# A change to a kernel

A Trainium2 kernel in raw Bass. Each change is traced through the code before it is run; then its result is given, and at the end why.

## The inputs

From the reference program:

~~~python
kernel_name = 'mk_flamingo_gated_d1_seqx_r8_5c7a4e'
~~~

The reference program's inputs, by name, type and shape:

~~~text
x: float32 [4, 256, 256]
ctx_512: float32 [4, 256, 64]
g_xattn: float32 [1]
g_ffn: float32 [1]
L0_xattn_Wq: float32 [64, 64]
L0_xattn_Wk: float32 [64, 64]
L0_xattn_gamma_raw: float32 []
L0_ffn_gate_w: float32 [8, 256]
L0_ffn_w_gate: float32 [8, 256, 176]
L0_ffn_w_up: float32 [8, 256, 176]
L0_ffn_w_down: float32 [8, 176, 256]
L0_ffn_sw_gate: float32 [256, 704]
L0_ffn_sw_up: float32 [256, 704]
L0_ffn_sw_down: float32 [704, 256]
L0_ffn_shared_gate_w: float32 [256, 1]
~~~

## The kernel

This version passes the check below. Parts that the changes do not touch are left out, as marked.

~~~python
from contextlib import ExitStack
import concourse.bass as bass
from concourse import mybir
ALU = mybir.AluOpType
ACT = mybir.ActivationFunctionType
F32 = mybir.dt.float32
F32R = mybir.dt.float32r
U32 = mybir.dt.uint32
P = 128
NB, NTOK, D, DC = 4, 256, 256, 64
KD = D // P
E, EI, SI = 8, 176, 704
MOE_CH = E * EI // P
CHUNKS = (E * EI + SI) // P
TAIL = E * EI + SI - CHUNKS * P
PAIRS = CHUNKS // 2
SLOTS = PAIRS + 1
TOPK = int(NTOK * 0.3)
ROUNDS = (TOPK + 7) // 8
EPS = 1e-5
CW = 10
TOPK_DONE = [1, 2, 3, 5, 7, 9, ROUNDS]
MADE_IN = {0: (), 1: (0,), 2: (1, 2)}
CB_WRITES = (MOE_CH + 1) // 2
BIG = 3.0e38
assert 2 * PAIRS == CHUNKS and TAIL == 64 and NTOK == 2 * P
PIECE = 1024
PIECES = []
# ... lines 29 to 31 left out
C_IOTA, C_HALF, C_SCAL, C_GW = P, P + 8, P + 9, P + 12
CONST = C_GW + KD * CW
WCOLS = PIECE * (len(PIECES) - 1) + 512
RING = 5
EARLY = 7
WARM_LOAD, WARM_COPY, WARM_TOPK, WARM_Y = 7, 3, 14, 7
def gu_at(chunk):
    n = PIECES.index(("tail", CHUNKS) if chunk == CHUNKS else ("gu", chunk - chunk % 2))
    return n, n * PIECE + (0 if chunk == CHUNKS else 512 * (chunk % 2))
def wd_at(chunk):
    n = PIECES.index(("tail", CHUNKS) if chunk == CHUNKS else ("wd", chunk - chunk % 4))
    return n, n * PIECE + (256 if chunk == CHUNKS else 256 * (chunk % 4))
def build(nc, x, qk_in, sel, const, wpack, out):
    x_v = x.rearrange("b (r p) d -> p (b r) d", p=P)
    out_v = out.rearrange("b (r p) d -> p (b r) d", p=P)
    NSLOT = NB * SLOTS
    with ExitStack() as ctx:
        def sb(name, shape, dt=F32):
            return ctx.enter_context(nc.sbuf_tensor(name, shape, dt))
        def sem(name):
            return ctx.enter_context(nc.semaphore(name))
        def bank(name):
            return ctx.enter_context(nc.psum_tensor(name, [P, 512], F32))
        gate_ps = [bank("gate0"), bank("gate1")]
        up_ps = [bank("up0"), bank("up1")]
        cb_ps = bank("cb")
        down_ps = [bank("down0"), bank("down1")]
        misc_ps = bank("misc")
        xs = sb("xs", [P, 2 * NB, D])
# ... lines 61 to 66 left out
        ident = const_sb[:, 0:P]
# ... lines 68 to 71 left out
        idle = sb("idle", [P, 512], mybir.dt.bfloat16)
        tscal = sb("tscal", [P, 3])
        coef = sb("coef", [P, 4])
        c_res, c_adj, c_ffn = coef[:, 1:2], coef[:, 2:3], tscal[:, 1:2]
        gw = sb("gw", [P, KD, 2 * CW], F32R)
        sel_raw = sb("sel_raw", [2 * CW, MOE_CH * P])
        sel_r = sb("sel_r", [2 * CW, MOE_CH * P], F32R)
        shared_w = sb("shared_w", [P, NB, 2])
        raw = sb("raw", [P, RING, PIECE])
        w_hi = sb("w_hi", [P, WCOLS], F32R)
# ... lines 82 to 101 left out
        tdz = sb("tdz", [P, 2, 2])
        wts = sb("wts", [P, 2, 3])
        pick = sb("pick", [P, 2, 2, E])
        comb = sb("comb", [P, 2, CW])
        comb_split = sb("comb_split", [P, 2, 2 * CW], F32R)
        cT = sb("cT", [2 * CW, NB * NTOK], F32R)
        act_in = sb("act_in", [P, 1])
        act_out = sb("act_out", [P, 1])
        silu_sb = sb("silu_sb", [P, 2, 512])
        h32 = sb("h32", [P, 2, 512])
        h_hi = sb("h_hi", [P, 3, 512], F32R)
        h_lo = sb("h_lo", [P, 3, 512], F32R)
        qk0_in, ctx_in, sel_in, const_in = (sem(n) for n in ("qk0_in", "ctx_in", "sel_in", "const_in"))
        x_in = [sem(f"x_in{b}") for b in range(NB)]
        raw_in = [sem(f"raw_in{s}") for s in range(RING)]
        out_sent = sem("out_sent")
        qk_ready, sim_ready, adjT_ready, yT_ready, logit_ready, cT_ready = (sem(n) for n in (
            "qk_ready", "sim_ready", "adjT_ready", "yT_ready", "logit_ready", "cT_ready"))
        gu_ready, cb_ready, down_done = sem("gu_ready"), sem("cb_ready"), sem("down_done")
        tscal_done, q_copied, sim_copied, tanh_done, th1_done, base_done, sel_done = (sem(n) for n in (
            "tscal_done", "q_copied", "sim_copied", "tanh_done", "th1_done", "base_done", "sel_done"))
        yhi_done, tdz_done, cT_copied, silu_done, hhi_done, whi_done = (sem(n) for n in (
            "yhi_done", "tdz_done", "cT_copied", "silu_done", "hhi_done", "whi_done"))
        zeroed, xstat_step, mv1_done, topk_step, adj_done, x2a_done, x2_done = (sem(n) for n in (
            "zeroed", "xstat_step", "mv1_done", "topk_step", "adj_done", "x2a_done", "x2_done"))
        stat2_step, mv2_done, y_done, ylo_done, route_step, dz_done, comb_done = (sem(n) for n in (
            "stat2_step", "mv2_done", "y_done", "ylo_done", "route_step", "dz_done", "comb_done"))
        t2_done, hid_done, moe_added, out_done, k_copied, shared_done = (sem(n) for n in (
            "t2_done", "hid_done", "moe_added", "out_done", "k_copied", "shared_done"))
# ... lines 131 to 135 left out
        def sim_bank(b, r):
            if b == 0:
                return (misc_ps, down_ps[1])[r][:, 0:NTOK]
            return (down_ps[1] if b == 1 else cb_ps)[:, r * NTOK:(r + 1) * NTOK]
        def yT_bank(b, k):
            return down_ps[0][:, 0:NTOK] if b == 0 and k == 1 else misc_ps[:, k * NTOK:(k + 1) * NTOK]
        def halves_of_y(b, k):
            return 1 + k if b == 0 else b + 2
        def qk_bank(b):
            return (up_ps[1], gate_ps[0], gate_ps[1], up_ps[0])[b]
        def hidden_made(eng, s):
            if s % SLOTS < CB_WRITES:
                eng.wait_ge(hid_done, s // SLOTS * CB_WRITES + s % SLOTS + 1)
            else:
                eng.wait_ge(t2_done, s + 1)
        block = ctx.enter_context(nc.Block())
        @block.sync
        def _(sp):
            first = 2 * DC + NTOK
            sp.dma_start(qk_sb[:, 0:first], qk_in[:, 0:first]).then_inc(qk0_in, 16)
            sp.dma_start(xs[:, 0:2, :], x_v[:, 0:2, :]).then_inc(x_in[0], 16)
            for n in range(len(PIECES)):
                if n >= RING:
                    sp.wait_ge(wlo_done, n - RING + 1)
                w = min(PIECE, WCOLS - n * PIECE)
                sp.dma_start(raw[:, n % RING, 0:w], wpack[:, n * PIECE:n * PIECE + w]).then_inc(raw_in[n % RING], 16)
                if n == 0:
                    sp.dma_start(qk_sb[:, first:], qk_in[:, first:]).then_inc(ctx_in, 16)
                if 1 <= n < NB:
                    b = n
                    sp.dma_start(xs[:, 2 * b:2 * b + 2, :], x_v[:, 2 * b:2 * b + 2, :]).then_inc(x_in[b], 16)
            for i in range(2 * NB):
                sp.wait_ge(out_done, i + 1)
                sp.dma_start(out_v[:, i, :], xs[:, i, :]).then_inc(out_sent, 16)
            sp.wait_ge(out_sent, 16 * 2 * NB)
        @block.tensor
        def _(pe):
            def query_key(b, ps):
                pe.matmul(ps[:, 0:NTOK], w_qk, ctxT[:, b * NTOK:(b + 1) * NTOK],
                          start=True, stop=True).then_inc(qk_ready, 1)
            def similarity(b):
                pe.wait_ge(q_copied, b + 1)
                pe.wait_ge(k_copied, b + 1)
                for r in range(2):
                    i = 2 * b + r
                    pe.matmul(sim_bank(b, r), qT[:, i * P:(i + 1) * P], kT[:, b * NTOK:(b + 1) * NTOK],
                              start=True, stop=True).then_inc(sim_ready, 1)
# ... lines 183 to 189 left out
            def transpose_y(b):
                for r in range(2):
                    pe.wait_ge(y_done, 2 * b + r + 1)
                    for k in range(KD):
                        half = pe.transpose(yT_bank(b, k)[:, r * P:(r + 1) * P], y[:, r, k * P:(k + 1) * P], ident)
                        if r == 1:
                            half.then_inc(yT_ready, 1)
            def logits(b):
# ... lines 198 to 200 left out
                for r in range(2):
                    for k in range(KD):
# ... lines 203 to 206 left out
                        last = pe.matmul(misc_ps[:, base:base + CW], yT_lo[:, b, at], gw[:, k, 0:CW],
                                         start=False, stop=(k == KD - 1), skip_group_check=True)
                last.then_inc(logit_ready, 1)
            def transpose_comb(b):
                pe.wait_ge(comb_done, b + 1)
                for r in range(2):
                    last = pe.transpose(misc_ps[0:2 * CW, r * P:(r + 1) * P], comb_split[:, r, :].bitcast(F32), ident)
                last.then_inc(cT_ready, 1)
            def gate_up(s, between=None):
                g, m = s // SLOTS, s % SLOTS
                if s >= 2:
                    pe.wait_ge(silu_done, s - 1)
                    pe.wait_ge(t2_done, s - 1)
                chunks = (2 * m, 2 * m + 1) if m < PAIRS else (CHUNKS,)
                for q, c in enumerate(chunks):
                    n, col = gu_at(c)
                    if g == 0:
                        pe.wait_ge(whi_done, n + 1)
                        pe.wait_ge(wlo_done, n + 1)
                    banks = (gate_ps, up_ps) if m < PAIRS else (gate_ps,)
                    for y_part, made, parts in ((yT_hi, yhi_done, (w_hi, w_lo)), (yT_lo, ylo_done, (w_hi,))):
                        for half, dst in enumerate(banks):
                            for k in range(KD):
                                if m == 0 and q == 0 and half == 0:
                                    pe.wait_ge(made, halves_of_y(g, k))
                                wk = slice(col + (half * KD + k) * P, col + (half * KD + k + 1) * P)
                                for w in parts:
                                    last = pe.matmul(dst[s % 2][:, q * NTOK:(q + 1) * NTOK], w[:, wk],
                                                     y_part[:, g, k * NTOK:(k + 1) * NTOK],
                                                     start=(y_part is yT_hi and k == 0 and w is w_hi),
                                                     stop=(y_part is yT_lo and k == KD - 1))
                    if q == 0 and between is not None:
                        between()
                last.then_inc(gu_ready, 1)
            def spread_c(s):
                g, m = s // SLOTS, s % SLOTS
                if m >= CB_WRITES:
                    return
                if m == 0:
                    pe.wait_ge(cT_copied, g + 1)
                    pe.wait_ge(sel_done, 1)
                if s >= 1:
                    pe.wait_ge(hid_done, g * CB_WRITES + m)
                if m == 0 and 1 <= g < NB - 1:
                    pe.wait_ge(sim_copied, 2 * (g + 2))
                for j in range(2 * m, min(2 * m + 2, MOE_CH)):
                    q = j % 2
                    last = pe.matmul(cb_ps[:, q * NTOK:(q + 1) * NTOK], sel_r[:, j * P:(j + 1) * P],
                                     cT[:, g * NTOK:(g + 1) * NTOK], start=True, stop=True)
                last.then_inc(cb_ready, 1)
            def down(s):
                g, m = s // SLOTS, s % SLOTS
                pe.wait_ge(hhi_done, s + 1)
                if m == 0 and g >= 1:
                    pe.wait_ge(moe_added, g)
                if m == MOE_CH // 2 and g >= 1:
                    pe.wait_ge(out_done, 2 * g)
                if s == MOE_CH // 2:
                    pe.wait_ge(sim_copied, 4)
                chunks = (2 * m, 2 * m + 1) if m < PAIRS else (CHUNKS,)
                if g == 0:
                    pe.wait_ge(whi_done, wd_at(chunks[-1])[0] + 1)
                    pe.wait_ge(wlo_done, wd_at(chunks[-1])[0] + 1)
                for h, parts in ((h_hi, (w_hi, w_lo)), (h_lo, (w_hi,))):
                    if h is h_lo:
                        pe.wait_ge(hlo_done, s + 1)
                    for q, c in enumerate(chunks):
                        rows = slice(0, P) if c < CHUNKS else slice(P - TAIL, P)
                        wc = slice(wd_at(c)[1], wd_at(c)[1] + D)
                        for r in range(2):
                            for w in parts:
                                last = pe.matmul(down_ps[c >= MOE_CH][:, r * D:(r + 1) * D],
                                                 h[rows, s % 3, q * NTOK + r * P:q * NTOK + (r + 1) * P], w[rows, wc],
                                                 start=(c in (0, MOE_CH) and r == 0 and h is h_hi and w is w_hi),
                                                 stop=(c in (MOE_CH - 1, CHUNKS) and h is h_lo),
                                                 skip_group_check=True)
                last.then_inc(down_done, 1)
            def keep_warm(n):
                for _ in range(n):
                    pe.matmul(cb_ps[:, :], idle[:, 0:P], idle[:, :], start=True, stop=True)
            pe.wait_ge(zeroed, 1)
            keep_warm(WARM_LOAD)
            pe.wait_ge(qk0_in, 16)
            query_key(0, qk_bank(0))
            keep_warm(WARM_COPY)
            similarity(0)
            pe.wait_ge(topk_step, 4 * (ROUNDS - 4))
            keep_warm(WARM_TOPK)
            pe.wait_ge(const_in, 16)
            transpose_adj(0)
            pe.wait_ge(ctx_in, 16)
            for b in range(1, NB):
                query_key(b, qk_bank(b))
# ... lines 300 to 302 left out
            transpose_y(0)
            pe.wait_ge(q_copied, NB)
            pe.wait_ge(k_copied, NB)
            for s in range(NSLOT):
                g, m = s // SLOTS, s % SLOTS
                gate_up(s, between={0: lambda: logits(g), 1: lambda: transpose_comb(g)}.get(m))
                if m in (1, 2):
                    spread_c(s - 1)
                if m == 8 and g + 1 < NB:
                    transpose_y(g + 1)
                if s >= 2:
                    down(s - 2)
                if m >= 2:
                    spread_c(s)
                if m == 6 and g + 2 < NB:
                    pe.wait_ge(hid_done, (g + 1) * CB_WRITES)
                    similarity(g + 2)
                if m == 6 and g + 1 < NB:
                    pe.wait_ge(cT_copied, g + 1)
                    transpose_adj(g + 1)
            down(NSLOT - 2)
            down(NSLOT - 1)
        @block.scalar
        def _(act):
            def weights_hi(n):
                w = min(PIECE, WCOLS - n * PIECE)
                act.wait_ge(raw_in[n % RING], 16 * (n // RING + 1))
                act.activation(w_hi[:, n * PIECE:n * PIECE + w], raw[:, n % RING, 0:w], ACT.Copy).then_inc(whi_done, 1)
            def copy_q(b):
                act.wait_ge(qk_ready, b + 1)
                act.activation(qT[:, b * NTOK:(b + 1) * NTOK], qk_bank(b)[0:DC, 0:NTOK], ACT.Copy).then_inc(q_copied, 1)
            def copy_k(b):
                act.activation(kT[:, b * NTOK:(b + 1) * NTOK], qk_bank(b)[DC:2 * DC, 0:NTOK], ACT.Copy).then_inc(k_copied, 1)
            def copy_sim(b):
                if b >= 1:
                    act.wait_ge(adj_done, 2 * b)
                for r in range(2):
                    act.wait_ge(sim_ready, 2 * b + 2)
                    if b == 0:
                        act.wait_ge(topk_step, 3 + r)
                    act.activation(sim[:, r, :], sim_bank(b, r), ACT.Copy).then_inc(sim_copied, 1)
            def tanh_sim(b):
                act.wait_ge(sim_copied, 2 * b + 2)
                act.activation(th1[:, :, :], sim[:, :, :], ACT.Tanh, scale=1.0 / 32).then_inc(tanh_done, 1)
                act.wait_ge(tanh_done, b + 1)
                act.activation(th1[:, :, :], th1[:, :, :], ACT.Copy, bias=1.0).then_inc(th1_done, 1)
            def residual_base(b):
                act.wait_ge(ln1_done, b + 1)
                for r in range(2):
                    act.activation(xs[:, 2 * b + r, :], xs[:, 2 * b + r, :], ACT.Identity,
                                   bias=ln1[:, b, 3, r:r + 1], scale=ln1[:, b, 2, r:r + 1]).then_inc(base_done, 1)
            def split_y(b):
                if b == 0:
                    for k in range(KD):
                        act.wait_ge(yT_ready, k + 1)
                        act.activation(yT_hi[:, 0, k * NTOK:(k + 1) * NTOK], yT_bank(0, k), ACT.Copy).then_inc(yhi_done, 1)
                else:
                    act.wait_ge(yT_ready, KD * (b + 1))
                    act.activation(yT_hi[:, b, :], misc_ps[:, :], ACT.Copy).then_inc(yhi_done, 1)
            def copy_cT(b):
                act.wait_ge(cT_ready, b + 1)
                act.activation(cT[:, b * NTOK:(b + 1) * NTOK], misc_ps[0:2 * CW, 0:NTOK], ACT.Copy).then_inc(cT_copied, 1)
            def silu(s):
                act.wait_ge(gu_ready, s + 1)
                if s >= 2:
                    act.wait_ge(t2_done, s - 1)
                if s % SLOTS < PAIRS:
                    act.activation(silu_sb[:, s % 2, :], gate_ps[s % 2][:, :], ACT.Silu).then_inc(silu_done, 1)
                else:
                    act.activation(silu_sb[P - TAIL:P, s % 2, 0:NTOK], gate_ps[s % 2][0:TAIL, 0:NTOK],
                                   ACT.Silu).then_inc(silu_done, 1)
            def hidden_hi(s):
                hidden_made(act, s)
                if s >= 3:
                    act.wait_ge(down_done, s - 2)
                rows, cols = (slice(0, P), 512) if s % SLOTS < PAIRS else (slice(P - TAIL, P), NTOK)
                act.activation(h_hi[rows, s % 3, 0:cols], h32[rows, s % 2, 0:cols], ACT.Copy).then_inc(hhi_done, 1)
            act.wait_ge(zeroed, 2)
            act.activation(act_out[:, :], act_in[:, :], ACT.Silu)
            act.wait_ge(const_in, 16)
            act.activation(tscal[:, 0:2], scal_sb[:, 0:2], ACT.Tanh).then_inc(tscal_done, 1)
            act.activation(tscal[:, 2:3], scal_sb[:, 2:3], ACT.Tanh, scale=0.5).then_inc(tscal_done, 1)
            copy_q(0)
            weights_hi(0)
            copy_sim(0)
            tanh_sim(0)
            for n in range(1, EARLY):
                weights_hi(n)
                if n == 2:
                    residual_base(0)
                if n == 4:
                    act.wait_ge(sel_in, 16)
                    act.activation(sel_r[:, :], sel_raw[:, :], ACT.Copy).then_inc(sel_done, 1)
            for b in range(1, NB):
                copy_q(b)
                copy_k(b)
# ... lines 399 to 401 left out
            for s in range(NSLOT):
# ... lines 403 to 412 left out
                    residual_base(g + 1)
                if m == 8 and g + 1 < NB:
                    split_y(g + 1)
                for made in MADE_IN.get(m, (m,)):
                    hidden_hi(g * SLOTS + made)
                if m == 8 and g + 2 < NB:
                    copy_sim(g + 2)
                    tanh_sim(g + 2)
        @block.vector
        def _(dve):
# ... lines 423 to 428 left out
            def x_stats(b):
                dve.wait_ge(x_in[b], 16)
                if b >= 1:
                    dve.wait_ge(mv1_done, 2 * b)
                stats(xs[:, 2 * b:2 * b + 2, :], st1, mv1[:, b, :, :], xstat_step, mv1_done, b)
            def topk_rounds(b, first, end):
                def follow(n):
                    if n >= 2:
                        dve.wait_ge(topk_step, n - 1)
                def source(k, r):
                    if k > 0:
                        return work[:, r, :]
                    return sim_bank(0, r) if b == 0 else sim[:, r, :]
                for k in range(first, end):
                    n = b * (4 * ROUNDS - 2) + 4 * k
                    for r in range(2):
                        if k == 0:
                            dve.wait_ge(*((sim_ready, r + 1) if b == 0 else (sim_copied, 2 * b + r + 1)))
                        follow(n + r)
                        dve.max(top8[:, r, :], source(k, r)).then_inc(topk_step, 1)
                    if k < ROUNDS - 1:
                        for r in range(2):
                            follow(n + 2 + r)
                            dve.match_replace(work[:, r, :], top8[:, r, :], source(k, r),
                                              -BIG).then_inc(topk_step, 1)
# ... lines 454 to 466 left out
            def finish_x2(b):
                xb = xs[:, 2 * b:2 * b + 2, :]
                dve.wait_ge(x2a_done, b + 1)
                dve.wait_ge(adjT_ready, b + 1)
                dve.scalar_tensor_tensor(xb, misc_ps[:, :].rearrange("p (r n) -> p r n", r=2), c_adj, xb,
                                         ALU.mult, ALU.add).then_inc(x2_done, 1)
                dve.wait_ge(x2_done, b + 1)
                stats(xb, st2, mv2, stat2_step, mv2_done, b)
            def normalise(b):
                dve.wait_ge(rs2_done, b + 1)
                if b >= 1:
                    dve.wait_ge(yT_ready, KD * b)
                for r in range(2):
                    dve.tensor_scalar(y[:, r, :], xs[:, 2 * b + r, :], mv2[:, r, 0:1], rs2[:, 1, r:r + 1],
                                      ALU.subtract, ALU.mult).then_inc(y_done, 1)
            def y_lo(b):
                if b == 0:
                    for k in range(KD):
                        at = slice(k * NTOK, (k + 1) * NTOK)
                        dve.wait_ge(yhi_done, halves_of_y(0, k))
                        dve.tensor_tensor(yT_lo[:, 0, at], yT_bank(0, k), yT_hi[:, 0, at].bitcast(F32),
                                          ALU.subtract).then_inc(ylo_done, 1)
                else:
                    dve.wait_ge(yhi_done, halves_of_y(b, 1))
                    dve.tensor_tensor(yT_lo[:, b, :], misc_ps[:, :], yT_hi[:, b, :].bitcast(F32),
                                      ALU.subtract).then_inc(ylo_done, 1)
            ROUTE = 13
            def route_first(b):
                n = b * ROUTE
                dve.wait_ge(logit_ready, b + 1)
                both = misc_ps[:, 0:4 * CW].rearrange("p (r h e) -> p r h e", r=2, h=2)
                dve.tensor_copy(lg[:, :, :], both[:, :, 0, :]).then_inc(lg_copied, 1)
                dve.wait_ge(lg_copied, b + 1)
                dve.tensor_tensor(lg[:, :, :], both[:, :, 1, :], lg[:, :, :], ALU.add).then_inc(route_step, 1)
                dve.wait_ge(route_step, n + 1)
                for r in range(2):
                    dve.max(lmax[:, r, :], lg[:, r, 0:E]).then_inc(route_step, 1)
                dve.wait_ge(route_step, n + 3)
                dve.tensor_tensor(dz[:, :, 1:2], lmax[:, :, 0:1], lmax[:, :, 1:2], ALU.subtract).then_inc(route_step, 1)
                dve.wait_ge(route_step, n + 4)
                dve.tensor_copy(dz[:, :, 0:1], lg[:, :, E:E + 1]).then_inc(dz_done, 1)
                for r in range(2):
                    dve.max_index(lidx[:, r, :], lmax[:, r, :], lg[:, r, 0:E]).then_inc(route_step, 1)
                dve.wait_ge(route_step, n + 6)
                dve.tensor_copy(lidf[:, :, :], lidx[:, :, 0:2]).then_inc(route_step, 1)
                dve.wait_ge(route_step, n + 7)
                dve.tensor_tensor(pick[:, :, :, :], iota8[:, None, None, :].to_broadcast([P, 2, 2, E]),
                                  lidf[:, :, :, None].to_broadcast([P, 2, 2, E]), ALU.is_equal).then_inc(route_step, 1)
            def route_second(b):
                n = b * ROUTE + 8
                dve.wait_ge(tdz_done, b + 1)
                dve.tensor_scalar(wts[:, :, 0:2], tdz[:, :, :], 0.5, 0.5, ALU.mult, ALU.add).then_inc(route_step, 1)
                dve.tensor_scalar(wts[:, :, 2:3], tdz[:, :, 1:2], -0.5, 0.5, ALU.mult, ALU.add).then_inc(route_step, 1)
                dve.wait_ge(route_step, n + 2)
                dve.tensor_tensor(pick[:, :, :, :], pick[:, :, :, :], wts[:, :, 1:3, None].to_broadcast([P, 2, 2, E]),
                                  ALU.mult).then_inc(route_step, 1)
                dve.wait_ge(route_step, n + 3)
                dve.tensor_tensor(comb[:, :, 0:E], pick[:, :, 0, :], pick[:, :, 1, :], ALU.add).then_inc(route_step, 1)
                dve.wait_ge(route_step, n + 4)
                if b >= 1:
                    dve.wait_ge(cT_ready, b)
                dve.tensor_copy(comb_split[:, :, 0:CW], comb[:, :, :]).then_inc(route_step, 1)
                dve.wait_ge(route_step, n + 5)
                dve.tensor_tensor(comb_split[:, :, CW:2 * CW], comb[:, :, :], comb_split[:, :, 0:CW].bitcast(F32),
                                  ALU.subtract).then_inc(comb_done, 1)
                dve.tensor_scalar(shared_w[:, b, :], wts[:, :, 0], c_ffn, None, ALU.mult).then_inc(shared_done, 1)
            def hidden_up(s):
                g, m = s // SLOTS, s % SLOTS
                rows, cols, up = (slice(0, P), 512, up_ps) if m < PAIRS else (slice(P - TAIL, P), NTOK, gate_ps)
                dve.wait_ge(silu_done, s + 1)
                if s >= 2:
                    dve.wait_ge(hlo_done, s - 1)
                h = h32[rows, s % 2, 0:cols]
                dve.tensor_tensor(h, silu_sb[rows, s % 2, 0:cols], up[s % 2][rows, 0:cols], ALU.mult).then_inc(t2_done, 1)
            def hidden_c(s):
                g, m = s // SLOTS, s % SLOTS
                if m >= CB_WRITES:
                    return
                dve.wait_ge(t2_done, s + 1)
                dve.wait_ge(cb_ready, g * CB_WRITES + m + 1)
                moe = h32[:, s % 2, 0:NTOK * min(2, MOE_CH - 2 * m)]
                dve.tensor_tensor(moe, moe, cb_ps[:, 0:moe.shape[1]], ALU.mult).then_inc(hid_done, 1)
            def add_moe(b):
                xb = xs[:, 2 * b:2 * b + 2, :]
                dve.wait_ge(down_done, SLOTS * b + MOE_CH // 2 + 1)
                dve.scalar_tensor_tensor(xb, down_ps[0][:, :].rearrange("p (r n) -> p r n", r=2), c_ffn, xb,
                                         ALU.mult, ALU.add).then_inc(moe_added, 1)
            def add_shared(b):
                dve.wait_ge(moe_added, b + 1)
                dve.wait_ge(shared_done, b + 1)
                dve.wait_ge(down_done, SLOTS * (b + 1))
                for r in range(2):
                    xr = xs[:, 2 * b + r, :]
                    dve.scalar_tensor_tensor(xr, down_ps[1][:, r * D:(r + 1) * D], shared_w[:, b, r:r + 1], xr,
                                             ALU.mult, ALU.add).then_inc(out_done, 1)
            dve.memset(idle[:, :], 0.0).then_inc(zeroed, 1)
            dve.memset(act_in[:, :], 0.0).then_inc(zeroed, 1)
            dve.memset(comb[:, :, :], 0.0).then_inc(zeroed, 1)
            dve.wait_ge(qk_ready, 1)
            dve.tensor_copy(kT[:, 0:NTOK], qk_bank(0)[DC:2 * DC, 0:NTOK]).then_inc(k_copied, 1)
            x_stats(0)
# ... lines 568 to 570 left out
            x_stats(1)
            normalise(0)
            y_lo(0)
            dve.wait_ge(zeroed, 3)
            for s in range(NSLOT):
                g, m = s // SLOTS, s % SLOTS
                b = g + 1
                if m == 0:
                    if b < NB:
                        topk_rounds(b, 0, 1)
                    route_first(g)
                    if g >= 1:
                        add_moe(g - 1)
                    route_second(g)
                if 2 < m < 5 and b < NB:
                    topk_rounds(b, *TOPK_DONE[m:m + 2])
                if m == 7 and b < NB:
                    finish_x2(b)
                    normalise(b)
                if m in (1, 2):
                    hidden_c(s - 1)
                hidden_up(s)
                if m >= 2:
                    hidden_c(s)
                if m in (0, 1, 2, 5) and b < NB:
                    topk_rounds(b, *TOPK_DONE[m:m + 2])
                if m == 5 and b < NB:
# ... lines 598 to 607 left out
        def _(pool):
# ... lines 609 to 622 left out
            def rstd2(b):
                pool.wait_ge(mv2_done, 2 * (b + 1))
                pool.tensor_scalar(rs2[:, 0, :], mv2[:, :, 1], EPS, None, ALU.add).then_inc(rs2_step, 1)
                pool.wait_ge(rs2_step, b + 1)
                pool.tensor_tensor(rs2[:, 1, :], rs2[:, 0, :], half_col, ALU.pow).then_inc(rs2_done, 1)
            def weights_lo(n):
                w = min(PIECE, WCOLS - n * PIECE)
                cols = slice(n * PIECE, n * PIECE + w)
                pool.wait_ge(whi_done, n + 1)
                pool.tensor_tensor(w_lo[:, cols], raw[:, n % RING, 0:w], w_hi[:, cols].bitcast(F32),
                                   ALU.subtract).then_inc(wlo_done, 1)
            def hidden_lo(s):
                rows, cols = (slice(0, P), 512) if s % SLOTS < PAIRS else (slice(P - TAIL, P), NTOK)
                pool.wait_ge(hhi_done, s + 1)
                if s % SLOTS == PAIRS:
                    pool.wait_ge(hlo_done, s)
                pool.tensor_tensor(h_lo[rows, s % 3, 0:cols], h32[rows, s % 2, 0:cols],
                                   h_hi[rows, s % 3, 0:cols].bitcast(F32), ALU.subtract).then_inc(hlo_done, 1)
                if s % SLOTS == PAIRS:
                    pool.wait_ge(hlo_done, s + 1)
            half_col = minus_half.to_broadcast([P, 2])
            pool.dma_start(const_sb[:, :], const).then_inc(const_in, 16)
            pool.dma_start(sel_raw[:, :], sel).then_inc(sel_in, 16)
            pool.wait_ge(tscal_done, 2)
            pool.tensor_scalar(coef[:, 3:4], tscal[:, 2:3], 0.125, 0.125, ALU.mult, ALU.add).then_inc(coef_step, 1)
            pool.tensor_scalar(coef[:, 0:1], tscal[:, 2:3], -0.5, 0.5, ALU.mult, ALU.add).then_inc(coef_step, 1)
            pool.wait_ge(coef_step, 2)
            pool.tensor_tensor(coef[:, 2:3], coef[:, 3:4], tscal[:, 0:1], ALU.mult).then_inc(coef_step, 1)
            pool.tensor_tensor(coef[:, 1:2], coef[:, 0:1], tscal[:, 0:1], ALU.mult).then_inc(coef_step, 1)
            pool.wait_ge(coef_step, 4)
            ln1_coefficients(0)
            gw_in = gw_raw.rearrange("p (k e) -> p k e", k=KD)
            pool.tensor_copy(gw[:, :, 0:CW], gw_in).then_inc(gw_split, 1)
            pool.wait_ge(gw_split, 1)
            pool.tensor_tensor(gw[:, :, CW:2 * CW], gw_in, gw[:, :, 0:CW].bitcast(F32), ALU.subtract).then_inc(gw_split, 1)
            for n in range(EARLY):
                weights_lo(n)
# ... lines 660 to 662 left out
            for s in range(NSLOT):
                g, m = s // SLOTS, s % SLOTS
                if m == 7 and g + 1 < NB:
                    rstd2(g + 1)
                for made in MADE_IN.get(m, (m,)):
                    hidden_lo(g * SLOTS + made)
                if g == 0 and EARLY + m < len(PIECES):
                    weights_lo(EARLY + m)
                if m == 1 and g >= 1 and g + 1 < NB:
                    ln1_coefficients(g + 1)
_SHAPE = (NB, NTOK, D)
def kernel(x, ctx_512, g_xattn, g_ffn, L0_xattn_Wq, L0_xattn_Wk, L0_xattn_gamma_raw, L0_ffn_gate_w, L0_ffn_w_gate,
# ... lines 675 to 677 left out
    from concourse.bass_utils import run_bass_kernel_spmd
    f = np.float32
    a = np.asarray
    gate = np.concatenate([a(L0_ffn_w_gate).transpose(1, 0, 2).reshape(D, E * EI), a(L0_ffn_sw_gate)], axis=1)
    up = np.concatenate([a(L0_ffn_w_up).transpose(1, 0, 2).reshape(D, E * EI), a(L0_ffn_sw_up)], axis=1)
    down = np.concatenate([a(L0_ffn_w_down).reshape(E * EI, D), a(L0_ffn_sw_down)], axis=0)
    whole = CHUNKS * P
    gu = np.stack([gate[:, :whole], up[:, :whole]]).reshape(2, KD, P, CHUNKS, P).transpose(2, 3, 0, 1, 4)
    wd = down[:whole].reshape(CHUNKS, P, D).transpose(1, 0, 2)
    wpack = np.zeros((P, WCOLS), f)
# ... lines 688 to 697 left out
    const = np.zeros((P, CONST), f)
# ... lines 699 to 704 left out
    gw[:, :, 0:E] = a(L0_ffn_gate_w).T.reshape(KD, P, E).transpose(1, 0, 2)
    gw[:, :, E] = a(L0_ffn_shared_gate_w).reshape(KD, P).T
    const[:, C_GW:] = gw.reshape(P, KD * CW)
    sel = np.zeros((2, CW, MOE_CH * P), f)
    sel[:, np.arange(E * EI) // EI, np.arange(E * EI)] = 1
    arrays = {
        "x": np.ascontiguousarray(x),
        "qk_in": np.concatenate([a(L0_xattn_Wq).T, a(L0_xattn_Wk).T,
                                 a(ctx_512).transpose(2, 0, 1).reshape(DC, NB * NTOK)], axis=1),
        "sel": sel.reshape(2 * CW, MOE_CH * P),
        "const": const,
        "wpack": wpack,
    }
    nc = bacc.Bacc("TRN2", target_bir_lowering=False, num_devices=1)
    aps = [nc.dram_tensor(n, v.shape, mybir.dt.from_np(v.dtype), kind="ExternalInput").ap() for n, v in arrays.items()]
    out = nc.dram_tensor("out", _SHAPE, F32, kind="ExternalOutput").ap()
# ... lines 721 to 724 left out
~~~

## The check

Each version is built for the chip and then run in the instruction-level simulator with its race detector on. The run must end, and the outputs must be finite and agree with the reference within bounds. A version can fail by a data race, a semaphore race, a deadlock, NaN or inf, wrong values, a read of memory that it has not written, or a refusal by the build. The simulator fills memory that was never written with NaN and refuses most reads of bytes that still belong to an earlier tile.

## Change 1, to the kernel above

~~~diff
--- before.py
+++ after.py
@@ -12,6 +12,7 @@
 E, EI, SI = 8, 176, 704
 MOE_CH = E * EI // P
 CHUNKS = (E * EI + SI) // P
+SH_CH = CHUNKS - MOE_CH
 TAIL = E * EI + SI - CHUNKS * P
 PAIRS = CHUNKS // 2
 SLOTS = PAIRS + 1
@@ -20,8 +21,8 @@
 EPS = 1e-5
 CW = 10
 TOPK_DONE = [1, 2, 3, 5, 7, 9, ROUNDS]
-MADE_IN = {0: (), 1: (0,), 2: (1, 2)}
-CB_WRITES = (MOE_CH + 1) // 2
+C_SLOT = SH_CH // 2
+C_SLOTS = PAIRS - C_SLOT
 BIG = 3.0e38
 assert 2 * PAIRS == CHUNKS and TAIL == 64 and NTOK == 2 * P
 PIECE = 1024
@@ -41,7 +42,13 @@
 def wd_at(chunk):
     n = PIECES.index(("tail", CHUNKS) if chunk == CHUNKS else ("wd", chunk - chunk % 4))
     return n, n * PIECE + (256 if chunk == CHUNKS else 256 * (chunk % 4))
-def build(nc, x, qk_in, sel, const, wpack, out):
+def is_expert(chunk):
+    return SH_CH <= chunk < CHUNKS
+def expert_rows(chunk):
+    first = (chunk - SH_CH) * P
+    return [(e, max(e * EI - first, 0), min((e + 1) * EI - first, P))
+            for e in range(first // EI, (first + P - 1) // EI + 1)]
+def build(nc, x, qk_in, const, wpack, out):
     x_v = x.rearrange("b (r p) d -> p (b r) d", p=P)
     out_v = out.rearrange("b (r p) d -> p (b r) d", p=P)
     NSLOT = NB * SLOTS
@@ -54,7 +61,7 @@
             return ctx.enter_context(nc.psum_tensor(name, [P, 512], F32))
         gate_ps = [bank("gate0"), bank("gate1")]
         up_ps = [bank("up0"), bank("up1")]
-        cb_ps = bank("cb")
+        sim_ps = bank("sim_ps")
         down_ps = [bank("down0"), bank("down1")]
         misc_ps = bank("misc")
         xs = sb("xs", [P, 2 * NB, D])
@@ -74,8 +81,6 @@
         coef = sb("coef", [P, 4])
         c_res, c_adj, c_ffn = coef[:, 1:2], coef[:, 2:3], tscal[:, 1:2]
         gw = sb("gw", [P, KD, 2 * CW], F32R)
-        sel_raw = sb("sel_raw", [2 * CW, MOE_CH * P])
-        sel_r = sb("sel_r", [2 * CW, MOE_CH * P], F32R)
         shared_w = sb("shared_w", [P, NB, 2])
         raw = sb("raw", [P, RING, PIECE])
         w_hi = sb("w_hi", [P, WCOLS], F32R)
@@ -102,24 +107,25 @@
         tdz = sb("tdz", [P, 2, 2])
         wts = sb("wts", [P, 2, 3])
         pick = sb("pick", [P, 2, 2, E])
-        comb = sb("comb", [P, 2, CW])
-        comb_split = sb("comb_split", [P, 2, 2 * CW], F32R)
-        cT = sb("cT", [2 * CW, NB * NTOK], F32R)
+        comb = sb("comb", [P, 2, E])
+        cT = sb("cT", [E, NTOK])
+        c_all = sb("c_all", [P, MOE_CH, NTOK])
         act_in = sb("act_in", [P, 1])
         act_out = sb("act_out", [P, 1])
         silu_sb = sb("silu_sb", [P, 2, 512])
         h32 = sb("h32", [P, 2, 512])
         h_hi = sb("h_hi", [P, 3, 512], F32R)
         h_lo = sb("h_lo", [P, 3, 512], F32R)
-        qk0_in, ctx_in, sel_in, const_in = (sem(n) for n in ("qk0_in", "ctx_in", "sel_in", "const_in"))
+        qk0_in, ctx_in, const_in = (sem(n) for n in ("qk0_in", "ctx_in", "const_in"))
+        c_in = [sem(f"c_in{m}") for m in range(C_SLOT, PAIRS)]
         x_in = [sem(f"x_in{b}") for b in range(NB)]
         raw_in = [sem(f"raw_in{s}") for s in range(RING)]
         out_sent = sem("out_sent")
         qk_ready, sim_ready, adjT_ready, yT_ready, logit_ready, cT_ready = (sem(n) for n in (
             "qk_ready", "sim_ready", "adjT_ready", "yT_ready", "logit_ready", "cT_ready"))
-        gu_ready, cb_ready, down_done = sem("gu_ready"), sem("cb_ready"), sem("down_done")
-        tscal_done, q_copied, sim_copied, tanh_done, th1_done, base_done, sel_done = (sem(n) for n in (
-            "tscal_done", "q_copied", "sim_copied", "tanh_done", "th1_done", "base_done", "sel_done"))
+        gu_ready, down_done = sem("gu_ready"), sem("down_done")
+        tscal_done, q_copied, sim_copied, tanh_done, th1_done, base_done = (sem(n) for n in (
+            "tscal_done", "q_copied", "sim_copied", "tanh_done", "th1_done", "base_done"))
         yhi_done, tdz_done, cT_copied, silu_done, hhi_done, whi_done = (sem(n) for n in (
             "yhi_done", "tdz_done", "cT_copied", "silu_done", "hhi_done", "whi_done"))
         zeroed, xstat_step, mv1_done, topk_step, adj_done, x2a_done, x2_done = (sem(n) for n in (
@@ -136,7 +142,7 @@
         def sim_bank(b, r):
             if b == 0:
                 return (misc_ps, down_ps[1])[r][:, 0:NTOK]
-            return (down_ps[1] if b == 1 else cb_ps)[:, r * NTOK:(r + 1) * NTOK]
+            return sim_ps[:, r * NTOK:(r + 1) * NTOK]
         def yT_bank(b, k):
             return down_ps[0][:, 0:NTOK] if b == 0 and k == 1 else misc_ps[:, k * NTOK:(k + 1) * NTOK]
         def halves_of_y(b, k):
@@ -144,17 +150,28 @@
         def qk_bank(b):
             return (up_ps[1], gate_ps[0], gate_ps[1], up_ps[0])[b]
         def hidden_made(eng, s):
-            if s % SLOTS < CB_WRITES:
-                eng.wait_ge(hid_done, s // SLOTS * CB_WRITES + s % SLOTS + 1)
+            if C_SLOT <= s % SLOTS < PAIRS:
+                eng.wait_ge(hid_done, s // SLOTS * C_SLOTS + s % SLOTS - C_SLOT + 1)
             else:
                 eng.wait_ge(t2_done, s + 1)
         block = ctx.enter_context(nc.Block())
         @block.sync
         def _(sp):
+            def spread_c(b):
+                sp.wait_ge(cT_copied, b + 1)
+                if b >= 1:
+                    sp.wait_ge(hid_done, C_SLOTS * b)
+                for chunk in range(SH_CH, CHUNKS):
+                    for e, lo, hi in expert_rows(chunk):
+                        sp.dma_start(c_all[lo:hi, chunk - SH_CH, :],
+                                     cT[e:e + 1, None, :].to_broadcast([1, hi - lo, NTOK])).then_inc(
+                                         c_in[chunk // 2 - C_SLOT], 16)
             first = 2 * DC + NTOK
             sp.dma_start(qk_sb[:, 0:first], qk_in[:, 0:first]).then_inc(qk0_in, 16)
             sp.dma_start(xs[:, 0:2, :], x_v[:, 0:2, :]).then_inc(x_in[0], 16)
             for n in range(len(PIECES)):
+                if n == len(PIECES) - 1:
+                    spread_c(0)
                 if n >= RING:
                     sp.wait_ge(wlo_done, n - RING + 1)
                 w = min(PIECE, WCOLS - n * PIECE)
@@ -164,9 +181,12 @@
                 if 1 <= n < NB:
                     b = n
                     sp.dma_start(xs[:, 2 * b:2 * b + 2, :], x_v[:, 2 * b:2 * b + 2, :]).then_inc(x_in[b], 16)
-            for i in range(2 * NB):
-                sp.wait_ge(out_done, i + 1)
-                sp.dma_start(out_v[:, i, :], xs[:, i, :]).then_inc(out_sent, 16)
+            for b in range(NB):
+                if b + 1 < NB:
+                    spread_c(b + 1)
+                for i in (2 * b, 2 * b + 1):
+                    sp.wait_ge(out_done, i + 1)
+                    sp.dma_start(out_v[:, i, :], xs[:, i, :]).then_inc(out_sent, 16)
             sp.wait_ge(out_sent, 16 * 2 * NB)
         @block.tensor
         def _(pe):
@@ -210,7 +230,7 @@
             def transpose_comb(b):
                 pe.wait_ge(comb_done, b + 1)
                 for r in range(2):
-                    last = pe.transpose(misc_ps[0:2 * CW, r * P:(r + 1) * P], comb_split[:, r, :].bitcast(F32), ident)
+                    last = pe.transpose(misc_ps[0:E, r * P:(r + 1) * P], comb[:, r, :], ident)
                 last.then_inc(cT_ready, 1)
             def gate_up(s, between=None):
                 g, m = s // SLOTS, s % SLOTS
@@ -238,31 +258,13 @@
                     if q == 0 and between is not None:
                         between()
                 last.then_inc(gu_ready, 1)
-            def spread_c(s):
-                g, m = s // SLOTS, s % SLOTS
-                if m >= CB_WRITES:
-                    return
-                if m == 0:
-                    pe.wait_ge(cT_copied, g + 1)
-                    pe.wait_ge(sel_done, 1)
-                if s >= 1:
-                    pe.wait_ge(hid_done, g * CB_WRITES + m)
-                if m == 0 and 1 <= g < NB - 1:
-                    pe.wait_ge(sim_copied, 2 * (g + 2))
-                for j in range(2 * m, min(2 * m + 2, MOE_CH)):
-                    q = j % 2
-                    last = pe.matmul(cb_ps[:, q * NTOK:(q + 1) * NTOK], sel_r[:, j * P:(j + 1) * P],
-                                     cT[:, g * NTOK:(g + 1) * NTOK], start=True, stop=True)
-                last.then_inc(cb_ready, 1)
             def down(s):
                 g, m = s // SLOTS, s % SLOTS
                 pe.wait_ge(hhi_done, s + 1)
                 if m == 0 and g >= 1:
+                    pe.wait_ge(out_done, 2 * g)
+                if m == C_SLOT and g >= 1:
                     pe.wait_ge(moe_added, g)
-                if m == MOE_CH // 2 and g >= 1:
-                    pe.wait_ge(out_done, 2 * g)
-                if s == MOE_CH // 2:
-                    pe.wait_ge(sim_copied, 4)
                 chunks = (2 * m, 2 * m + 1) if m < PAIRS else (CHUNKS,)
                 if g == 0:
                     pe.wait_ge(whi_done, wd_at(chunks[-1])[0] + 1)
@@ -275,15 +277,15 @@
                         wc = slice(wd_at(c)[1], wd_at(c)[1] + D)
                         for r in range(2):
                             for w in parts:
-                                last = pe.matmul(down_ps[c >= MOE_CH][:, r * D:(r + 1) * D],
+                                last = pe.matmul(down_ps[0 if is_expert(c) else 1][:, r * D:(r + 1) * D],
                                                  h[rows, s % 3, q * NTOK + r * P:q * NTOK + (r + 1) * P], w[rows, wc],
-                                                 start=(c in (0, MOE_CH) and r == 0 and h is h_hi and w is w_hi),
-                                                 stop=(c in (MOE_CH - 1, CHUNKS) and h is h_lo),
+                                                 start=(c in (0, SH_CH) and r == 0 and h is h_hi and w is w_hi),
+                                                 stop=(c in (CHUNKS - 1, CHUNKS) and h is h_lo),
                                                  skip_group_check=True)
                 last.then_inc(down_done, 1)
             def keep_warm(n):
                 for _ in range(n):
-                    pe.matmul(cb_ps[:, :], idle[:, 0:P], idle[:, :], start=True, stop=True)
+                    pe.matmul(down_ps[0][:, :], idle[:, 0:P], idle[:, :], start=True, stop=True)
             pe.wait_ge(zeroed, 1)
             keep_warm(WARM_LOAD)
             pe.wait_ge(qk0_in, 16)
@@ -306,16 +308,12 @@
             for s in range(NSLOT):
                 g, m = s // SLOTS, s % SLOTS
                 gate_up(s, between={0: lambda: logits(g), 1: lambda: transpose_comb(g)}.get(m))
-                if m in (1, 2):
-                    spread_c(s - 1)
                 if m == 8 and g + 1 < NB:
                     transpose_y(g + 1)
                 if s >= 2:
                     down(s - 2)
-                if m >= 2:
-                    spread_c(s)
                 if m == 6 and g + 2 < NB:
-                    pe.wait_ge(hid_done, (g + 1) * CB_WRITES)
+                    pe.wait_ge(sim_copied, 2 * (g + 2))
                     similarity(g + 2)
                 if m == 6 and g + 1 < NB:
                     pe.wait_ge(cT_copied, g + 1)
@@ -361,7 +359,9 @@
                     act.activation(yT_hi[:, b, :], misc_ps[:, :], ACT.Copy).then_inc(yhi_done, 1)
             def copy_cT(b):
                 act.wait_ge(cT_ready, b + 1)
-                act.activation(cT[:, b * NTOK:(b + 1) * NTOK], misc_ps[0:2 * CW, 0:NTOK], ACT.Copy).then_inc(cT_copied, 1)
+                if b >= 1:
+                    act.wait_ge(hid_done, C_SLOTS * b)
+                act.activation(cT[:, :], misc_ps[0:E, 0:NTOK], ACT.Copy).then_inc(cT_copied, 1)
             def silu(s):
                 act.wait_ge(gu_ready, s + 1)
                 if s >= 2:
@@ -390,9 +390,6 @@
                 weights_hi(n)
                 if n == 2:
                     residual_base(0)
-                if n == 4:
-                    act.wait_ge(sel_in, 16)
-                    act.activation(sel_r[:, :], sel_raw[:, :], ACT.Copy).then_inc(sel_done, 1)
             for b in range(1, NB):
                 copy_q(b)
                 copy_k(b)
@@ -413,8 +410,7 @@
                     residual_base(g + 1)
                 if m == 8 and g + 1 < NB:
                     split_y(g + 1)
-                for made in MADE_IN.get(m, (m,)):
-                    hidden_hi(g * SLOTS + made)
+                hidden_hi(s)
                 if m == 8 and g + 2 < NB:
                     copy_sim(g + 2)
                     tanh_sim(g + 2)
@@ -490,7 +486,7 @@
                     dve.wait_ge(yhi_done, halves_of_y(b, 1))
                     dve.tensor_tensor(yT_lo[:, b, :], misc_ps[:, :], yT_hi[:, b, :].bitcast(F32),
                                       ALU.subtract).then_inc(ylo_done, 1)
-            ROUTE = 13
+            ROUTE = 11
             def route_first(b):
                 n = b * ROUTE
                 dve.wait_ge(logit_ready, b + 1)
@@ -521,14 +517,9 @@
                 dve.tensor_tensor(pick[:, :, :, :], pick[:, :, :, :], wts[:, :, 1:3, None].to_broadcast([P, 2, 2, E]),
                                   ALU.mult).then_inc(route_step, 1)
                 dve.wait_ge(route_step, n + 3)
-                dve.tensor_tensor(comb[:, :, 0:E], pick[:, :, 0, :], pick[:, :, 1, :], ALU.add).then_inc(route_step, 1)
-                dve.wait_ge(route_step, n + 4)
                 if b >= 1:
                     dve.wait_ge(cT_ready, b)
-                dve.tensor_copy(comb_split[:, :, 0:CW], comb[:, :, :]).then_inc(route_step, 1)
-                dve.wait_ge(route_step, n + 5)
-                dve.tensor_tensor(comb_split[:, :, CW:2 * CW], comb[:, :, :], comb_split[:, :, 0:CW].bitcast(F32),
-                                  ALU.subtract).then_inc(comb_done, 1)
+                dve.tensor_tensor(comb[:, :, :], pick[:, :, 0, :], pick[:, :, 1, :], ALU.add).then_inc(comb_done, 1)
                 dve.tensor_scalar(shared_w[:, b, :], wts[:, :, 0], c_ffn, None, ALU.mult).then_inc(shared_done, 1)
             def hidden_up(s):
                 g, m = s // SLOTS, s % SLOTS
@@ -540,15 +531,17 @@
                 dve.tensor_tensor(h, silu_sb[rows, s % 2, 0:cols], up[s % 2][rows, 0:cols], ALU.mult).then_inc(t2_done, 1)
             def hidden_c(s):
                 g, m = s // SLOTS, s % SLOTS
-                if m >= CB_WRITES:
+                if not C_SLOT <= m < PAIRS:
                     return
+                first = max(2 * m, SH_CH)
+                chunks = 2 * m + 2 - first
                 dve.wait_ge(t2_done, s + 1)
-                dve.wait_ge(cb_ready, g * CB_WRITES + m + 1)
-                moe = h32[:, s % 2, 0:NTOK * min(2, MOE_CH - 2 * m)]
-                dve.tensor_tensor(moe, moe, cb_ps[:, 0:moe.shape[1]], ALU.mult).then_inc(hid_done, 1)
+                dve.wait_ge(c_in[m - C_SLOT], 16 * (g + 1) * sum(len(expert_rows(first + n)) for n in range(chunks)))
+                h = h32[:, s % 2, (first - 2 * m) * NTOK:2 * NTOK].rearrange("p (q n) -> p q n", n=NTOK)
+                dve.tensor_tensor(h, h, c_all[:, first - SH_CH:first - SH_CH + chunks, :], ALU.mult).then_inc(hid_done, 1)
             def add_moe(b):
                 xb = xs[:, 2 * b:2 * b + 2, :]
-                dve.wait_ge(down_done, SLOTS * b + MOE_CH // 2 + 1)
+                dve.wait_ge(down_done, SLOTS * b + PAIRS)
                 dve.scalar_tensor_tensor(xb, down_ps[0][:, :].rearrange("p (r n) -> p r n", r=2), c_ffn, xb,
                                          ALU.mult, ALU.add).then_inc(moe_added, 1)
             def add_shared(b):
@@ -561,7 +554,6 @@
                                              ALU.mult, ALU.add).then_inc(out_done, 1)
             dve.memset(idle[:, :], 0.0).then_inc(zeroed, 1)
             dve.memset(act_in[:, :], 0.0).then_inc(zeroed, 1)
-            dve.memset(comb[:, :, :], 0.0).then_inc(zeroed, 1)
             dve.wait_ge(qk_ready, 1)
             dve.tensor_copy(kT[:, 0:NTOK], qk_bank(0)[DC:2 * DC, 0:NTOK]).then_inc(k_copied, 1)
             x_stats(0)
@@ -571,7 +563,6 @@
             x_stats(1)
             normalise(0)
             y_lo(0)
-            dve.wait_ge(zeroed, 3)
             for s in range(NSLOT):
                 g, m = s // SLOTS, s % SLOTS
                 b = g + 1
@@ -579,19 +570,16 @@
                     if b < NB:
                         topk_rounds(b, 0, 1)
                     route_first(g)
-                    if g >= 1:
-                        add_moe(g - 1)
                     route_second(g)
                 if 2 < m < 5 and b < NB:
                     topk_rounds(b, *TOPK_DONE[m:m + 2])
                 if m == 7 and b < NB:
                     finish_x2(b)
                     normalise(b)
-                if m in (1, 2):
-                    hidden_c(s - 1)
                 hidden_up(s)
-                if m >= 2:
-                    hidden_c(s)
+                hidden_c(s)
+                if m == 0 and g >= 1:
+                    add_moe(g - 1)
                 if m in (0, 1, 2, 5) and b < NB:
                     topk_rounds(b, *TOPK_DONE[m:m + 2])
                 if m == 5 and b < NB:
@@ -642,7 +630,6 @@
                     pool.wait_ge(hlo_done, s + 1)
             half_col = minus_half.to_broadcast([P, 2])
             pool.dma_start(const_sb[:, :], const).then_inc(const_in, 16)
-            pool.dma_start(sel_raw[:, :], sel).then_inc(sel_in, 16)
             pool.wait_ge(tscal_done, 2)
             pool.tensor_scalar(coef[:, 3:4], tscal[:, 2:3], 0.125, 0.125, ALU.mult, ALU.add).then_inc(coef_step, 1)
             pool.tensor_scalar(coef[:, 0:1], tscal[:, 2:3], -0.5, 0.5, ALU.mult, ALU.add).then_inc(coef_step, 1)
@@ -664,8 +651,7 @@
                 g, m = s // SLOTS, s % SLOTS
                 if m == 7 and g + 1 < NB:
                     rstd2(g + 1)
-                for made in MADE_IN.get(m, (m,)):
-                    hidden_lo(g * SLOTS + made)
+                hidden_lo(s)
                 if g == 0 and EARLY + m < len(PIECES):
                     weights_lo(EARLY + m)
                 if m == 1 and g >= 1 and g + 1 < NB:
@@ -678,9 +664,11 @@
     from concourse.bass_utils import run_bass_kernel_spmd
     f = np.float32
     a = np.asarray
-    gate = np.concatenate([a(L0_ffn_w_gate).transpose(1, 0, 2).reshape(D, E * EI), a(L0_ffn_sw_gate)], axis=1)
-    up = np.concatenate([a(L0_ffn_w_up).transpose(1, 0, 2).reshape(D, E * EI), a(L0_ffn_sw_up)], axis=1)
-    down = np.concatenate([a(L0_ffn_w_down).reshape(E * EI, D), a(L0_ffn_sw_down)], axis=0)
+    def side_by_side(shared, experts):
+        return np.concatenate([shared[:, :SH_CH * P], experts, shared[:, SH_CH * P:]], axis=1)
+    gate = side_by_side(a(L0_ffn_sw_gate), a(L0_ffn_w_gate).transpose(1, 0, 2).reshape(D, E * EI))
+    up = side_by_side(a(L0_ffn_sw_up), a(L0_ffn_w_up).transpose(1, 0, 2).reshape(D, E * EI))
+    down = side_by_side(a(L0_ffn_sw_down).T, a(L0_ffn_w_down).reshape(E * EI, D).T).T
     whole = CHUNKS * P
     gu = np.stack([gate[:, :whole], up[:, :whole]]).reshape(2, KD, P, CHUNKS, P).transpose(2, 3, 0, 1, 4)
     wd = down[:whole].reshape(CHUNKS, P, D).transpose(1, 0, 2)
@@ -705,13 +693,10 @@
     gw[:, :, 0:E] = a(L0_ffn_gate_w).T.reshape(KD, P, E).transpose(1, 0, 2)
     gw[:, :, E] = a(L0_ffn_shared_gate_w).reshape(KD, P).T
     const[:, C_GW:] = gw.reshape(P, KD * CW)
-    sel = np.zeros((2, CW, MOE_CH * P), f)
-    sel[:, np.arange(E * EI) // EI, np.arange(E * EI)] = 1
     arrays = {
         "x": np.ascontiguousarray(x),
         "qk_in": np.concatenate([a(L0_xattn_Wq).T, a(L0_xattn_Wk).T,
                                  a(ctx_512).transpose(2, 0, 1).reshape(DC, NB * NTOK)], axis=1),
-        "sel": sel.reshape(2 * CW, MOE_CH * P),
         "const": const,
         "wpack": wpack,
     }
~~~

### Trace

1. Hunks in order.
   - Constants: `SH_CH`, `C_SLOT` and `C_SLOTS` replace `MADE_IN` and `CB_WRITES`.
   - Helpers: `is_expert` and `expert_rows` are new, and `build` loses `sel`.
   - PSUM: `cb_ps` becomes `sim_ps`.
   - SBUF: `sel_raw`, `sel_r` and `comb_split` go, `comb` and `cT` shrink, `c_all` arrives.
   - Semaphores: `c_in` (6) arrives; `sel_in`, `cb_ready` and `sel_done` go.
   - `sim_bank(1)` moves to `sim_ps`; `hidden_made` is reindexed.
   - SP gets `spread_c` before the last piece and in the output loop.
   - PE: `transpose_comb` reads `comb`, the selector matmuls go, the `down` waits and banks swap, `keep_warm` uses `down_ps[0]`, and `similarity` waits `sim_copied`.
   - ACT: `copy_cT` waits `hid_done`; `hidden_hi(s)` runs in its own slot.
   - DVE: `ROUTE` is 11, `hidden_c` reads `c_all`, `add_moe` moves, the `comb` memset goes.
   - Pool runs `hidden_lo(s)` directly. The host reorders the weights.

2. Numbers. E*EI = 1408, so MOE_CH = 11, CHUNKS = 16, SH_CH = 5, C_SLOT = 2, PAIRS = 8, SLOTS = 9, C_SLOTS = 6. Shared columns are 5*128 + 64 = 704, matching `side_by_side`: chunks 0-4 shared, 5-15 experts, tail shared. The `down` form transposes twice, so its rows follow the same order.

3. Space. `c_all` takes 11*256*4 = 11264 bytes per partition, equal to the two removed selector tensors (2*5632). `cT` falls from 4096 to 1024 bytes. SBUF shrinks.

4. Does `expert_rows` cover every partition? Chunk 5: first = 0, e = 0, rows 0-128. Chunk 6: first = 128, e = 0 rows 0-48, e = 1 rows 48-128. Chunk 15: first = 1280, e = 7, rows 0-128. The ranges tile 128 rows, so `c_all` is wholly written.

5. Is the DMA legal? Destination `c_all[lo:hi, chunk - SH_CH, :]` has shape [n,256]; source `cT[e:e+1, None, :].to_broadcast([1, hi - lo, NTOK])` has shape [1,n,256]. Counts match, dtypes are both F32. The source stays on one partition with a zero step in a later dim; the Trainium skill's DMA page takes the partition from dim 0 only and lets a source repeat. The destination steps partitions in dim 0. The skill does not say whether the builder objects to the extra unit dim, so a small doubt stays.

6. Can a `c_in` wait pass early? Several DMAs share one semaphore, the hazard named on that page. `hidden_c` waits `16 * (g + 1) * sum(...)`, the full total of all DMAs issued so far: for m = 2, chunk 5 alone, 16 at g = 0. The next batch is held by `sp.wait_ge(hid_done, C_SLOTS * b)`, so no later increment can fill in. Indices chunk // 2 - 2 run 0..5, in range.

7. Reuse of `cT` and `c_all`. `copy_cT(1)` waits `hid_done` 6. All six `hidden_c` of group 0 have by then waited for every DMA that reads `cT`, so the overwrite is ordered. SP waits `cT_copied` before reading and the same 6 before overwriting `c_all`.

8. Does SP block a piece needed for `cT_copied` 1? The names imply 8 gu pieces, 4 wd and a tail, 13 in all (the list is left out). `spread_c(0)` comes after n = 11, whose wait is `wlo_done` 7, met by the EARLY loop. Only the last piece is delayed; WCOLS gives it 512 columns, the tail size, first split at slot 5 and first used by PE at slot 8. With b = 0, SP next waits `cT_copied` 2 before the outputs of 0; nothing in the pipeline waits on `out_sent`, so no cycle.

9. `hidden_hi(0)` and `hidden_lo(0)` now run in slot 0. They need `t2_done` 1, after `route_second(0)`, which needs `tdz_done`. The ACT line producing it is among the left-out lines before `hidden_hi`; its exact slot is not visible. Pool's `weights_lo(7)` now follows `hidden_lo(0)`; of the weight pieces, `gate_up(0)` before it needs only the first gu piece.

10. Route counts. `route_first`: 1 + 2 + 1 + 2 + 1 + 1 = 8. `route_second`: 2 + 1 = 3, total 11 = `ROUTE`. The `comb` add waits n + 3 and, from b = 1, `cT_ready` b, which protects the earlier transpose read. Rewriting `pick` in the next group follows `logit_ready`, behind `transpose_comb`, which waited `comb_done`. `comb` is fully written, so the lost memset leaves no hole; `zeroed` still reaches 2 for ACT.

11. Accumulation. Slot 2 holds chunk 4 (bank 1) and chunk 5 (bank 0). `start` fires for c = 0 and c = 5 at r = 0, h_hi, w_hi, clearing the whole bank; r = 1 then overwrites clear bits, as the PSUM page describes. `add_moe` waits 9b + 8, covering `down` m = 0..7 and so chunk 15. `add_shared` waits 9(b + 1), after the tail.

12. Bank reuse. `down` at m = 0 writes `down_ps[1]` after `out_done` 2g; at m = 2 it writes `down_ps[0]` after `moe_added` g. At g = 0 the sim data in `down_ps[1]` was read by ACT and DVE work ahead of `hhi_done` 1. `yT_bank(0,1)` in `down_ps[0]` was read before `ylo_done`, on which `gate_up(0)` waits.

13. Does the earlier `out_done` wait close a loop? `down(9)` issues in PE slot 10+1 = 11 and needs `add_shared(0)`, which needs `down_done` 9 (PE slot 10) and `moe_added` 1. `add_moe(0)` needs `down_done` 8, from `down(7)` in PE slot 9 after `gate_up(9)`; DVE reaches it after `hidden_up(9)`, so it is met. `add_shared` must run on DVE before `hidden_up(12)`, because `gate_up(12)` follows `down(9)`. Its call lies in left-out lines; a call at m = 1 or 2 is safe, one at m >= 3 after `hidden_up` would hang. The printed lines do not settle it.

14. `sim_ps`: `similarity(2)` waits `sim_copied` 4, so `copy_sim(1)` has read it; `similarity(3)` waits 6. For b >= 1 top-k reads `sim`, not the bank. `keep_warm` on `down_ps[0]` precedes `transpose_y(0)` on the same engine, and matmuls finish in order.

15. `hidden_c` shapes: m = 2 gives h32 columns 256:512 as [P,1,256] against `c_all[:, 0:1, :]`; m = 7 gives [P,2,256] against 9:11. `hidden_made` waits g*6 + m - 1, the matching count.

16. Weighing. No printed line yields a fault. The riskiest new access is the broadcast DMA into `c_all`, closed by the full-total `c_in` wait and the `hid_done` hold. What remains is a hang if the unseen `add_shared` call sits late, then a builder refusal of the DMA shapes. The forecast is a pass.

Verdict before the run: it passes the check (chance of passing: 73 in 100).

### Result

The version passed the check.

## Why change 1 passed

A near version failed with a data race:

~~~text
PsumBankConflict: PSUM bank conflict (core 0): Activation READ(sim_ps) and the earlier PE WRITE(sim_ps) both use PSUM bank 4, partitions 0-31, and nothing orders them: the earlier instruction is PE instruction #43 and engine Activation is only synchronized with PE instructions through #36.
Prior Instruction I-230 :  PE Matmult out=[dt.float32@sim_ps_set:[[512, 128], [1, 512]]] in=[dt.bfloat16@idle_set:[[512, 128], [1, 512]], dt.bfloat16@idle_set:[[512, 128], [1, 128]]] start_tensor_calc=True stop_tensor_calc=True tile_size=(128, 128) tile_position=(0, 0) 
[cut]
~~~

From that version to this one:

~~~diff
--- before.py
+++ after.py
@@ -286,5 +286,5 @@
             def keep_warm(n):
                 for _ in range(n):
-                    pe.matmul(sim_ps[:, :], idle[:, 0:P], idle[:, :], start=True, stop=True)
+                    pe.matmul(down_ps[0][:, :], idle[:, 0:P], idle[:, :], start=True, stop=True)
             pe.wait_ge(zeroed, 1)
             keep_warm(WARM_LOAD)
~~~

The easiest place to break is the old `cb_ps` bank, now `sim_ps`. Every `sim_bank(b, r)` with b >= 1 now lies there, so it holds scores until `copy_sim(b)` has read them. Before the change, `sim_bank(1, r)` was `down_ps[1]`, so warm-up matmuls into `cb_ps` could not touch those scores.

The line that keeps it right is `pe.matmul(down_ps[0][:, :], idle[:, 0:P], ...)`. The near version differs only there, writing `sim_ps[:, :]`. Its message names a PE write fed by `idle_set` and an Activation read of `sim_ps`. ACT is synchronized with PE only through #36, while the write is #43.

The likely reader is `copy_sim(1)`, which waits `sim_ready` 4. The write is likely the last of `keep_warm(WARM_Y)`, 7 matmuls whose call is not printed. Counted without waits, 7 + 1 + 3 + 2 + 14 + 4 + 3 + 2 = 36 ends at `similarity(1)`, if the unprinted `transpose_adj(0)` makes four transposes, and 36 + 7 = 43.

The message supplies the conflict. The Trainium skill's PSUM page says two engines on one bank and quadrant at the same time collide on the chip (not run). Here `down_ps[0]` is free: `transpose_y(0)` and `down` write it later on the same queue.

The trace in hindsight. Step 14 comes nearest the deciding line: it places `keep_warm` on `down_ps[0]` before `transpose_y(0)` and orders `similarity(2)` and `similarity(3)` behind `sim_copied` 4 and 6. It did not ask what warm-up in `sim_ps` would do after `similarity(1)`, the risk the near run exposes; the use of `WARM_Y` is unprinted.

Recounted and right: 6 `hid_done` per group, `ROUTE` 8 + 3 = 11, 13 pieces, `wlo_done` 7.

The pass settles, for the build and simulator, step 5's doubt about DMA shapes and step 13's possible hang from a late `add_shared`, which the passing version does not have. Steps 9 and 13 rested on left-out lines; step 8 inferred the piece list.

To carry over. When a PSUM bank used for warm-up matmuls is given live data, check every warm-up call issued after that data is written: it needs another bank or quadrant, or to be ordered after the reader, or, if it writes only other columns, before the reader, for example by a wait.
